# A change to a kernel

A Trainium2 kernel in Tile. Each change is traced through the code before it is run; then its result is given, and at the end why.

## The reference

~~~python
import numpy as np
import jax
import jax.numpy as jnp
def _softmax(x, axis=-1):
    return jax.nn.softmax(x, axis=axis)
def _gelu(x):
    return jax.nn.gelu(x, approximate=True)
def _silu(x):
    return jax.nn.silu(x)
def _sigmoid(x):
    return jax.nn.sigmoid(x)
def _layernorm(x, axis=-1, eps=1e-5):
    m = jnp.mean(x, axis=axis, keepdims=True)
    v = jnp.var(x, axis=axis, keepdims=True)
    return (x - m) / jnp.sqrt(v + eps)
def _scatter_add(tgt, idx, src, axis=0):
    return tgt.at[idx].add(src)
def _segment_sum(src, seg, n):
    return jax.ops.segment_sum(src, seg, n)
kernel_name = 'mk_adj_resnorm_d2_adj_256_068f74'
def setup_inputs(seed: int = 0):
    np.random.seed(seed)
    _w = jnp.asarray
    def _rec_inputs():
        import jax
        import jax.numpy as jnp
        _gk = jax.random.key(seed)
        x = -0.0005207 + 1.001 * jax.random.normal(jax.random.fold_in(_gk, 1), (2708, 256), jnp.float32)
        _w = (1.0 + jnp.arange(2708, dtype=jnp.float32)) ** -0.5
        _w = _w / _w.mean()
        _pij = jnp.clip(0.00590842 * _w[:, None] * _w[None, :], 0.0, 1.0)
        _a = jax.random.uniform(jax.random.fold_in(_gk, 2), (2708, 2708)) < _pij
        _a = jnp.logical_or(_a, jnp.eye(2708, dtype=bool))
        _af = _a.astype(jnp.float32)
        _af = _af * jax.random.uniform(jax.random.fold_in(_gk, 3), (2708, 2708), jnp.float32, 0.05, 1)
        adj = _af
        return x, adj
    x, adj = _rec_inputs()
    def _L0_gnn_setup():
        import jax, jax.numpy as jnp
        import numpy as np
        D_IN = 256
        D_ATTN = 64
        STEPS = 2
        TOP_P = 0.9
        TAU = 1.0
        LN_EPS = 1e-05
        N_NODES = 8192
        def _top_p_attention(X, W1, W2, W3):
            q = X @ W1.T @ W2.T
            k = X @ W3.T
            logits = q @ k.T / TAU
            probs = jax.nn.softmax(logits, axis=-1)
            idx = jnp.argsort(-probs, axis=-1)
            sp = jnp.take_along_axis(probs, idx, axis=-1)
            cs = jnp.cumsum(sp, axis=-1)
            keep_sorted = cs - sp < TOP_P
            rows = jnp.arange(probs.shape[0])[:, None]
            mask = jnp.zeros(probs.shape, dtype=bool).at[rows, idx].set(keep_sorted)
            A = probs * mask
            return A / jnp.maximum(A.sum(-1, keepdims=True), 1e-12)
        key = jax.random.key(seed)
        ks = jax.random.split(key, 8)
        N, d, da, steps = (N_NODES, D_IN, D_ATTN, STEPS)
        X = jax.random.normal(ks[0], (N, d), dtype=jnp.float32)
        S = jax.random.uniform(ks[1], (N, N), dtype=jnp.float32)
        W1 = jax.random.normal(ks[2], (da, d), dtype=jnp.float32) / np.sqrt(d)
        W2 = jax.random.normal(ks[3], (da, da), dtype=jnp.float32) / np.sqrt(da)
        W3 = jax.random.normal(ks[4], (da, d), dtype=jnp.float32) / np.sqrt(d)
        U1 = jax.random.normal(ks[5], (steps, d, d), dtype=jnp.float32) / np.sqrt(d)
        U2 = jax.random.normal(ks[6], (steps, d, d), dtype=jnp.float32) / np.sqrt(d)
        ln_g = jnp.ones((d,), dtype=jnp.float32)
        ln_b = jnp.zeros((d,), dtype=jnp.float32)
        return {'X': X, 'S': S, 'W1': W1, 'W2': W2, 'W3': W3, 'U1': U1, 'U2': U2, 'ln_g': ln_g, 'ln_b': ln_b}
    _L0_gnn_all = _L0_gnn_setup()
    _L0_gnn_in = {k: v for k, v in _L0_gnn_all.items() if k in ('W1', 'W2', 'W3', 'U1', 'U2', 'ln_g', 'ln_b', )}
    del _L0_gnn_all
    def _L1_gnn_setup():
        import jax, jax.numpy as jnp
        import numpy as np
        N = 4096
        IN_F = 256
        OUT_F = 64
        H = 4
        NEG_SLOPE = 0.2
        key = jax.random.key(seed)
        k1, k2, k3, k4 = jax.random.split(key, 4)
        x = jax.random.normal(k1, (N, IN_F), dtype=jnp.float32)
        adj = jax.random.randint(k2, (N, N), 0, 2).astype(jnp.float32)
        limW = float(np.sqrt(6.0 / (IN_F + OUT_F)))
        W = jax.random.uniform(k3, (H, IN_F, OUT_F), minval=-limW, maxval=limW, dtype=jnp.float32)
        lima = float(np.sqrt(6.0 / (2 * OUT_F + 1)))
        a = jax.random.uniform(k4, (H, 2 * OUT_F, 1), minval=-lima, maxval=lima, dtype=jnp.float32)
        return {'x': x, 'adj': adj, 'W': W, 'a': a}
    _L1_gnn_all = _L1_gnn_setup()
    _L1_gnn_in = {k: v for k, v in _L1_gnn_all.items() if k in ('W', 'a', )}
    del _L1_gnn_all
    return {
        "x": x,
        "adj": adj,
        "L0_gnn_W1": _L0_gnn_in["W1"],
        "L0_gnn_W2": _L0_gnn_in["W2"],
        "L0_gnn_W3": _L0_gnn_in["W3"],
        "L0_gnn_U1": _L0_gnn_in["U1"],
        "L0_gnn_U2": _L0_gnn_in["U2"],
        "L0_gnn_ln_g": _L0_gnn_in["ln_g"],
        "L0_gnn_ln_b": _L0_gnn_in["ln_b"],
        "L1_gnn_W": _L1_gnn_in["W"],
        "L1_gnn_a": _L1_gnn_in["a"],
    }
def reference(x, adj, L0_gnn_W1, L0_gnn_W2, L0_gnn_W3, L0_gnn_U1, L0_gnn_U2, L0_gnn_ln_g, L0_gnn_ln_b, L1_gnn_W, L1_gnn_a):
    import jax
    import jax.numpy as jnp
    def _L0_gnn_ref(X, S, W1, W2, W3, U1, U2, ln_g, ln_b):
        import jax, jax.numpy as jnp
        import numpy as np
        D_IN = 256
        D_ATTN = 64
        STEPS = 2
        TOP_P = 0.9
        TAU = 1.0
        LN_EPS = 1e-05
        N_NODES = 8192
        def _top_p_attention(X, W1, W2, W3):
            q = X @ W1.T @ W2.T
            k = X @ W3.T
            logits = q @ k.T / TAU
            probs = jax.nn.softmax(logits, axis=-1)
            idx = jnp.argsort(-probs, axis=-1)
            sp = jnp.take_along_axis(probs, idx, axis=-1)
            cs = jnp.cumsum(sp, axis=-1)
            keep_sorted = cs - sp < TOP_P
            rows = jnp.arange(probs.shape[0])[:, None]
            mask = jnp.zeros(probs.shape, dtype=bool).at[rows, idx].set(keep_sorted)
            A = probs * mask
            return A / jnp.maximum(A.sum(-1, keepdims=True), 1e-12)
        N = X.shape[0]
        R = S + jnp.eye(N, dtype=X.dtype)
        R = R / R.sum(-1, keepdims=True)
        Z = jnp.zeros_like(X)
        Xf = X
        Xa = X
        for n in range(STEPS):
            A = _top_p_attention(Xa, W1, W2, W3)
            Xf = R @ Xf
            Xa = A @ Xa
            Z = Z + Xf @ U1[n].T + Xa @ U2[n].T
        h = X + Z
        mu = h.mean(-1, keepdims=True)
        var = jnp.mean((h - mu) ** 2, axis=-1, keepdims=True)
        return (h - mu) / jnp.sqrt(var + LN_EPS) * ln_g + ln_b
    def _L1_gnn_ref(x, adj, W, a):
        import jax, jax.numpy as jnp
        import numpy as np
        N = 4096
        IN_F = 256
        OUT_F = 64
        H = 4
        NEG_SLOPE = 0.2
        n = x.shape[0]
        h, _, fo = W.shape
        Wh = jnp.einsum('nd,hdo->nho', x, W)
        a_src = a[:, :fo, 0]
        a_dst = a[:, fo:, 0]
        s_i = jnp.einsum('nho,ho->nh', Wh, a_src)
        s_j = jnp.einsum('nho,ho->nh', Wh, a_dst)
        e = jax.nn.leaky_relu(s_i[:, None, :] + s_j[None, :, :], NEG_SLOPE)
        idx = jnp.arange(n)
        adj_sl = adj.at[idx, idx].set(1.0)
        mask = (adj_sl != 0)[:, :, None]
        e_masked = jnp.where(mask, e, -jnp.inf)
        attention = jax.nn.softmax(e_masked, axis=1)
        h_prime = jnp.einsum('ijh,jho->iho', attention, Wh)
        return h_prime.reshape(n, h * fo)
    x = _layernorm(x + _L0_gnn_ref(x, adj, L0_gnn_W1, L0_gnn_W2, L0_gnn_W3, L0_gnn_U1, L0_gnn_U2, L0_gnn_ln_g, L0_gnn_ln_b), axis=-1)
    x = _layernorm(x + _L1_gnn_ref(x, adj, L1_gnn_W, L1_gnn_a), axis=-1)
    return x
~~~

## The kernel

This version passes the check below. Parts that the changes do not touch are left out, as marked.

~~~python
from contextlib import ExitStack
import concourse.bass as bass
import concourse.tile as tile
from concourse import mybir
from concourse.masks import make_identity
from concourse._compat import with_exitstack
F32 = mybir.dt.float32
BF16 = mybir.dt.bfloat16
I32 = mybir.dt.int32
AF = mybir.ActivationFunctionType
ALU = mybir.AluOpType
AX = mybir.AxisListType
PSUM = bass.MemoryType.PSUM
P = 128
TOP_P = 0.9
LN_EPS = 1e-5
NEG_SLOPE = 0.2
CHUNK = 512
# ... lines 19 to 46 left out
):
    nc = tc.nc
    N, D = x.shape
    DA = w1T.shape[1]
    STEPS = u1T.shape[0]
    H, _, FO = gat_w.shape
    DC = D // P
    NT = (N + P - 1) // P
    rows = [P] * 16 + [110] * 6
    assert sum(rows) == N and len(rows) == NT
    off = [sum(rows[:t]) for t in range(NT + 1)]
    chunks = [(c, min(CHUNK, N - c)) for c in range(0, N, CHUNK)]
    HT = NT // 2
    groups = []
    for t in range(NT):
        if groups and len(groups[-1]) < 4 and rows[groups[-1][0]] == rows[t]:
            groups[-1].append(t)
        else:
            groups.append([t])
    assert STEPS == 2 and DC == 2 and DA == 64 and H * FO == D
    const = ctx.enter_context(tc.tile_pool(name="const", bufs=1))
    small = ctx.enter_context(tc.tile_pool(name="small", bufs=4))
    def by_tile(dst, src, nt0=0, nt1=NT):
        t = nt0
        while t < nt1:
# ... lines 72 to 74 left out
            nc.sync.dma_start(
                dst[: rows[t], t - nt0 : u - nt0, :],
                src[off[t] : off[u]].rearrange("(t p) d -> p t d", p=rows[t]),
            )
            t = u
    xe = const.tile([P, NT, D + 1], F32, name="xe")
    nc.gpsimd.memset(xe[:, :, D : D + 1], 1.0)
# ... lines 82 to 89 stand in the diff
    kept = ctx.enter_context(tc.tile_pool(name="kept", bufs=1, space=bass.MemoryType.DRAM))
    vd = [kept.tile([P, D], F32, name=f"v_{t}") for t in range(NT)]
    bad = const.tile([1, 1], I32, name="bad")
    g_sb = const.tile([P, D], F32, name="g_sb")
    b_sb = const.tile([P, D], F32, name="b_sb")
    nc.scalar.dma_start(g_sb, ln_g.partition_broadcast(P))
    nc.scalar.dma_start(b_sb, ln_b.partition_broadcast(P))
    LATE = 4
    x_late = const.tile([P, LATE, D], F32, name="x_late")
    engines = {nc.tensor.engine, nc.scalar.engine, nc.vector.engine, nc.gpsimd.engine}
    def load_x(dst):
        step = 4
        for t0 in range(0, NT, step):
            by_tile(dst[:, t0:, 0:D], x, t0, min(t0 + step, NT))
    def layernorm(dst, src, m):
        st = small.tile([P, 6], F32, name="ln_st")
        nc.vector.bn_stats(st[:m], src)
# ... lines 107 to 119 stand in the diff
            nc.tensor.transpose(tp[:, c, :m], xe[:m, t, c * P : (c + 1) * P], ident[:m, :m])
        xT = pool.tile([P, DC, P], F32, name="xT")
        nc.scalar.copy(xT[:, :, :m], tp[:, 0:DC, :m])
        yield
        wp = room().rearrange("p a b -> p (a b)")
        for c in range(DC):
            nc.tensor.matmul(
                wp[:m, : D + 2 * H], xT[:, c, :m], wx[:, c, :],
                start=(c == 0), stop=(c == DC - 1),
            )
        nc.scalar.activation(sb[:m, t, :], wp[:m, D : D + H], AF.Exp)
        nc.scalar.activation(tj[:m, t, :], wp[:m, D : D + H], AF.Exp, scale=NEG_SLOPE - 1.0)
        nc.scalar.copy(s_src[:m, t, :], wp[:m, D + H : D + 2 * H])
        vt = pool.tile([P, D], F32, name="cs")
        for h in range(H):
            cols = slice(h * FO, (h + 1) * FO)
# ... lines 136 to 165 stand in the diff
    assert all(rows[t] == rows[span[0]] for span in spans for t in span)
    shared = [
        kept.tile([len(span) * H, rows[span[0]]], F32, name=f"shared{g}")
        for g, span in enumerate(spans)
    ]
    line = const.tile([GT * H, P], F32, name="line")
    def share(g, tr):
        span, m = spans[g], rows[spans[g][0]]
        k = len(span) * H
        nc.tensor.transpose(
            tr[:k, 0, :m],
            s_src[:m, span[0] : span[-1] + 1, :].rearrange("p t h -> p (t h)"), ident[:m, :m],
# ... lines 178 to 180 left out
    def spread(g, r):
        lines = shared[g].rearrange("(t h) m -> h t m", h=H)
# ... lines 183 to 189 left out
    def room(pool):
        return [
            pool.tile([P, N], F32, name="e")[:, : 2 * GW].rearrange("p (h i) -> p h i", h=2)
            for _ in range(2)
        ]
    def turned(e, m, n, pool, ps, copy):
        grp = groups[n]
        tr = ps.tile([P, 4, P], F32, name="tr")
        for q, t in enumerate(grp):
            nc.tensor.transpose(
                tr[: rows[t], q, :m], e[:m, off[t] : off[t + 1]], ident[:m, :m]
# ... lines 201 to 216 left out
    def general_layer0():
        with ExitStack() as l0:
            rowp = l0.enter_context(tc.tile_pool(name="rowp", bufs=2))
            w0 = l0.enter_context(tc.tile_pool(name="w0", bufs=1))
            w1_sb = w0.tile([P, DC, DA], F32, name="w1_sb")
            w3_sb = w0.tile([P, DC, DA], F32, name="w3_sb")
            w2_sb = w0.tile([P, DA], F32, name="w2_sb")
            u_sb = w0.tile([P, STEPS, 2, DC, D], F32, name="u_sb")
# ... lines 225 to 233 left out
            halves = w0.tile([P, NB], F32, name="halves")
            for k in range(NB):
                nc.gpsimd.memset(halves[:, k : k + 1], 2.0 ** (-k))
            keep = l0.enter_context(tc.tile_pool(name="keep", bufs=1))
            ep = l0.enter_context(tc.tile_pool(name="ep", bufs=2))
            wk = l0.enter_context(tc.tile_pool(name="wk", bufs=1))
            tpp = l0.enter_context(tc.tile_pool(name="tpp", bufs=4))
            adjp = l0.enter_context(tc.tile_pool(name="adjp", bufs=2))
            ps_lg = l0.enter_context(tc.tile_pool(name="ps_lg", bufs=2, space=PSUM))
            ps_tr = l0.enter_context(tc.tile_pool(name="ps_tr", bufs=2, space=PSUM))
            ps_ac = l0.enter_context(tc.tile_pool(name="ps_ac", bufs=2, space=PSUM))
            ps_sm = l0.enter_context(tc.tile_pool(name="ps_sm", bufs=2, space=PSUM))
            qT = keep.tile([P, N], F32, name="qT")
            kT = keep.tile([P, N], F32, name="kT")
            xf1 = keep.tile([P, NT, D], F32, name="xf1")
            xa1 = keep.tile([P, NT, D], F32, name="xa1")
            rinv = keep.tile([P, NT], F32, name="rinv")
            def project(s, t, src):
# ... lines 252 to 254 left out
                for c in range(DC):
                    nc.tensor.transpose(tp[:, c, :m], src[:m, c * P : (c + 1) * P], ident[:m, :m])
                xT = rowp.tile([P, DC, P], F32, name="xT")
                nc.scalar.copy(xT[:, :, :m], tp[:, :, :m])
                pj = ps_sm.tile([P, 3, P], F32, name="sm")
                for n, w in enumerate((w1_sb, w3_sb)):
                    for c in range(DC):
                        nc.tensor.matmul(
                            pj[lo:hi, n, :m], w[:, c, :], xT[:, c, :m],
# ... lines 264 to 290 left out
            def top_p(t, e, tau):
# ... lines 292 to 303 left out
                for k, j in enumerate(jumps):
# ... lines 305 to 310 left out
                    nc.vector.scalar_tensor_tensor(
                        cand[:m], hit[:m], down, cand[:m], op0=ALU.add, op1=ALU.mult
                    )
                bits = small.tile([P, NB], F32, name="bits")
                nc.vector.tensor_scalar(bits[:m], halves[:m], cand[:m], None, op0=ALU.mult)
                nc.vector.tensor_add(cand[:m], cand[:m], bits[:m, 1:2])
                for k in range(1, NB):
# ... lines 318 to 323 left out
                    nc.vector.scalar_tensor_tensor(
                        cand[:m], hit[:m], bits[:m, low : low + 1], cand[:m],
                        op0=ALU.subtract, op1=ALU.add,
# ... lines 327 to 332 left out
                same = wk.tile([P, N], BF16, name="same")
                n_same = small.tile([P, 1], F32, name="n_same")
                nc.vector.tensor_scalar(
                    same[:m], e[:m], theta[:m], None,
                    op0=ALU.is_equal, op1=ALU.add, accum_out=n_same[:m],
                )
                ntheta = small.tile([P, 1], F32, name="ntheta")
                nc.vector.tensor_scalar(ntheta[:m], theta[:m], -1.0, None, op0=ALU.mult)
                rth = small.tile([P, 1], F32, name="rth")
                nc.vector.reciprocal(rth[:m], theta[:m])
                above = small.tile([P, 1], F32, name="above")
                nc.vector.scalar_tensor_tensor(
                    above[:m], n_same[:m], ntheta[:m], mass[:m], op0=ALU.mult, op1=ALU.add
                )
                need = small.tile([P, 1], F32, name="need")
                nc.vector.tensor_sub(need[:m], tau[:m], above[:m])
                nc.vector.tensor_mul(need[:m], need[:m], rth[:m])
                nc.vector.tensor_scalar(need[:m], need[:m], 0.5, 1.0, op0=ALU.max, op1=ALU.add)
                count = wk.tile([P, N], F32, name="scr")
                nc.vector.tensor_tensor_scan(
                    count[:m], same[:m], same[:m], 0.0, op0=ALU.add, op1=ALU.max
# ... lines 354 to 357 left out
                nc.vector.scalar_tensor_tensor(
                    e[:m], same[:m], ntheta[:m], e[:m],
                    op0=ALU.mult, op1=ALU.add, accum_out=mass[:m],
                )
                rden = small.tile([P, 1], F32, name="rden")
                nc.vector.reciprocal(rden[:m], mass[:m])
                return rden
            def attend(t, e, rden, cur, dst):
                m = rows[t]
                ac = ps_ac.tile([P, CHUNK], F32, name="ac")
                def turn_next(n):
                    return turned(e, m, n, tpp, ps_tr, nc.scalar.copy) if n < len(groups) else None
                weigh(ac[:m, :D], turn_next(0), m, lambda j: cur[: rows[j], j, 0:D], turn_next)
                nc.scalar.activation(dst, ac[:m, :D], AF.Copy, scale=rden[:m])
            def walk(s, t, dst):
                m = rows[t]
                blk = adjp.tile([P, NT, P], F32, name="blk")
                by_tile(blk[:, :, :m], adjT[:, off[t] : off[t + 1]])
# ... lines 376 to 382 left out
                r = rinv[:m, t : t + 1]
                if s == 0:
                    rsum = small.tile([P, 1], F32, name="rsum")
                    nc.vector.tensor_scalar(rsum[:m], ac[:m, D : D + 1], 1.0, None, op0=ALU.add)
                    nc.vector.reciprocal(r, rsum[:m])
                own = rowp.tile([P, D], F32, name="own")
                nc.vector.tensor_add(own[:m], ac[:m, :D], cur[:m, t, 0:D])
                nc.vector.tensor_scalar(dst, own[:m], r, None, op0=ALU.mult)
            def finish(t, xf2, xa2):
                m = rows[t]
                terms = (xf1[:m, t, :], xa1[:m, t, :], xf2[:m], xa2[:m])
                yT = rowp.tile([P, STEPS * 2 * DC, P], F32, name="yT")
                for n in range(STEPS):
                    tp = ps_sm.tile([P, 2 * DC, P], F32, name="sm")
                    for k in range(2):
                        for c in range(DC):
                            nc.tensor.transpose(
                                tp[:, k * DC + c, :m],
                                terms[2 * n + k][:, c * P : (c + 1) * P], ident[:m, :m],
# ... lines 402 to 406 left out
                    nc.tensor.matmul(
                        zp[:m, :D], yT[:, n, :m], us[:, n, :],
                        start=(n == 0), stop=(n == STEPS * 2 * DC - 1),
                    )
# ... lines 411 to 421 stand in the diff
                cur = xe if s == 0 else xa1
                ahead = scores(s, 0)
                for t in range(NT):
                    m = rows[t]
# ... lines 426 to 430 left out
                    else:
                        xf = rowp.tile([P, D], F32, name="xf2")
                        xa = rowp.tile([P, D], F32, name="xa2")
# ... lines 434 to 438 left out
                    else:
                        finish(t, xf, xa)
            for t in range(NT):
                for _ in sources(t, rowp, lambda: ps_tr.tile([P, 4, P], F32, name="tr")):
# ... lines 443 to 453 stand in the diff
            l0.enter_context(tc.tile_pool(name=name, bufs=bufs, space=PSUM))
            for name, bufs in (("ps_lg", 2), ("ps_wk", 1), ("ps_at", 1), ("ps_tr", 2))
        )
        HN = N // 2
# ... lines 458 to 461 left out
        u_sb = w0.tile([P, 2, DC, STEPS, D], F32, name="u_sb")
        wkqk = w0.tile([P, DC, 3, DA], F32, name="wkqk")
        tmp = heldp.tile([P, D], F32, name="xa1")
        w1_raw = tmp[:, 0:P].rearrange("p (c e) -> p c e", c=DC)
        w2_sb = tmp[:DA, P : P + DA]
        w1_sb = heldp.tile([P, D], F32, name="xa1")[:DA].rearrange("p (c d) -> p c d", c=DC)
# ... lines 468 to 471 left out
        xm = keep.tile([P, NT, D], F32, name="xm")
# ... lines 473 to 476 left out
        def constant(name, value, width=1, pool=w0):
# ... lines 478 to 484 left out
        ones = constant("ones", 1.0, 1, const)
        place = w0.tile([P, 8], F32, name="place")
        for k in range(8):
            nc.gpsimd.memset(place[:, k : k + 1], float(k))
        facts = [
            [
                constant(f"fact{s}{k}", v, NT, const)
                for k, v in enumerate((1.0, 1.0, 0.0, float(sorted_[s]), 0.0))
            ]
            for s in range(STEPS)
        ]
        wants = const.tile([P, NT, SEGS], F32, name="wants")
# ... lines 497 to 510 stand in the diff
        nc.vector.tensor_copy(w1_sb, tr[:DA, 0:DC, :])
        for c in range(DC):
            tr = ps_tr.tile([P, 4, P], F32, name="tr")
            nc.tensor.matmul(
# ... lines 515 to 517 left out
        def project(s, c0, w, pj, xT, copy_q, copy_k):
            for lo, hi, h in ((c0, min(c0 + w, HN), 0), (max(c0, HN), c0 + w, 1)):
# ... lines 520 to 523 left out
                for c in range(DC):
                    nc.tensor.matmul(
                        pj[:, at], wkqk[:, c, h : h + 2].rearrange("p h e -> p (h e)"),
                        xT[:, c, at], start=(c == 0), stop=(c == DC - 1),
                    )
                copy_k(kT[s][here, lo - h * HN : hi - h * HN], pj[here, at])
                copy_q(qT[there, lo:hi], pj[there, at])
                nc.gpsimd.dma_start(qT[here, lo:hi], qT[there, lo:hi])
        def turn(src, m, tp, copy, xT=None):
            if xT is None:
                xT = rowp.tile([P, DC, P], F32, name="xT")
            for c in range(DC):
                nc.tensor.transpose(
                    tp[:, c, :m], src[:m, c * P : (c + 1) * P], ident[:m, :m]
# ... lines 538 to 540 left out
        def scores(s, t):
            m = rows[t]
            cols = slice(off[t], off[t + 1])
            e = ep.tile([P, N], F32, name="e")
            halves = e.rearrange("p (h n) -> p h n", h=2)
            zp = small.tile([P, 3], F32, name="zp")
            for n, (c0, w) in enumerate(pieces):
                lg = ps_lg.tile([P, 2, CHUNK], F32, name="lg")
                for h in range(2):
                    part = slice(h * DA, (h + 1) * DA)
                    nc.tensor.matmul(
                        lg[:m, h, :w], qT[part, cols], kT[s][part, c0 : c0 + w],
# ... lines 553 to 558 left out
                if n == 1:
                    yield
# ... lines 561 to 566 left out
        def new(name, m):
            return small.tile([P, 1], F32, name=name)[:m]
        def tally(t, e, rth, func, name):
            m = rows[t]
            acc = new(name, m)
            junk = wk.tile([P, HN], F32, name="junk").bitcast(BF16)
# ... lines 573 to 576 left out
        def survey(t, e, z, tau):
# ... lines 578 to 580 left out
            nc.gpsimd.tensor_scalar(
                y, y, LN2 / 2.0 ** 23, -127.0 * LN2, op0=ALU.mult, op1=ALU.add
            )
            nc.gpsimd.tensor_scalar(
                slope, y, -GUESS[2], -GUESS[1], op0=ALU.mult, op1=ALU.add
            )
            yield
# ... lines 588 to 590 left out
            nc.gpsimd.tensor_scalar(pos, sign, 0.5, N / 2 + 0.5, op0=ALU.mult, op1=ALU.add)
            nc.gpsimd.tensor_tensor(pos, pos, minus1[:m], op=ALU.pow)
            nc.gpsimd.tensor_mul(kept, tau, rth)
            yield
            over = tally(t, e, rth, AF.Relu, "over")
            yield
            nc.gpsimd.tensor_sub(kept, kept, over)
            nc.gpsimd.tensor_scalar(g, kept, -STEP[0], STEP[1], op0=ALU.mult, op1=ALU.add)
            nc.gpsimd.tensor_mul(g, g, pos)
            nc.gpsimd.tensor_scalar(g, g, 1.0 + STEP[0], STEP[3], op0=ALU.add, op1=ALU.min)
            nc.gpsimd.tensor_scalar(g, g, STEP[2], None, op0=ALU.max)
            nc.gpsimd.tensor_tensor(g, g, power[:m], op=ALU.pow)
            nc.gpsimd.tensor_mul(rth1, rth, g)
            sign = tally(t, e, rth1, AF.Sign, "sign")
            yield
            over = tally(t, e, rth1, AF.Relu, "over")
            yield
            return rth1, sign, over
        def bound(t, e, z, tau, rth, sign, over):
# ... lines 610 to 625 left out
            low, rest = new("low", m), new("rest", m)
# ... lines 627 to 642 left out
        def settle(s, t, e, cand, tau):
            m = rows[t]
            want = sorted_[s]
            _, nxt, most, above, left = (f[:m, t : t + 1] for f in facts[s])
            nc.vector.tensor_reduce(most, cand[:, :, 7], axis=AX.X, op=ALU.max)
            flat = cand.rearrange("p n k -> p (n k)")
# ... lines 649 to 706 left out
        def search(s, t):
            e, z, tau = yield from scores(s, t)
            if s:
                seen = yield from survey(t, e, z, tau)
                src, rest = bound(t, e, z, tau, *seen)
            else:
                src, rest = e, tau
# ... lines 714 to 717 left out
        def walks():
            queue = [
# ... lines 720 to 722 left out
            def load(s, t, j0, j1):
                m = rows[t]
                blk = adjp.tile([P, NT - HT, P], F32, name="blk")
                by_tile(blk[:, :, :m], adjT[:, off[t] : off[t + 1]], j0, j1)
                return blk
            ahead = load(*queue[0])
            for n, (s, t, j0, j1) in enumerate(queue):
                m = rows[t]
                cur, w = (xe, D + 1) if s == 0 else (xm, D)
                while s and unfinished:
                    yield True
                blk = ahead
                if n + 1 < len(queue):
                    ahead = load(*queue[n + 1])
                if j0 == 0:
                    ac = ps_wk.tile([P, CHUNK], F32, name="walk")
                    if s and t >= NT - LATE:
                        ca = x_late[:, t - NT + LATE, :]
                    else:
                        ca = finp.tile([P, D], F32, name="ca", bufs=4)
                    if s:
                        cb = finp.tile([P, D], F32, name="cb")
                        nc.sync.dma_start(ca[:m], x[off[t] : off[t + 1], :])
                        nc.sync.dma_start(cb[:m], c2[t][:m])
                        if t in c3:
                            assert t in stored
                            held[t] = finp.tile([P, D], F32, name="cc")
                            nc.sync.dma_start(held[t][:m], c3[t][:m])
                    else:
                        nc.sync.dma_start(ca[:m], c1[t][:m])
                for j in range(j0, j1):
# ... lines 754 to 757 left out
                    if j == NT - 1:
                        doing.append(after_walk0(t, ac, ca) if s == 0 else finish(t, ac, ca, cb))
                        next(doing[-1])
                    yield j == NT - 1
        def after_walk0(t, ac, ca):
            m = rows[t]
            unfinished.add(t)
            r = rinv[:m, t : t + 1]
            xf = rowp.tile([P, D + 1], F32, name="xf")
            nc.vector.tensor_add(xf[:m], ac[:m, : D + 1], xe[:m, t, :])
            nc.vector.reciprocal(r, xf[:m, D : D + 1])
            yield
            nc.gpsimd.tensor_scalar(xf[:m, :D], xf[:m, :D], r, None, op0=ALU.mult)
            nc.gpsimd.tensor_add(xm[:m, t, :], xf[:m, :D], ca[:m])
            unfinished.remove(t)
        pair = []
        def after_attention0(t, xa):
            m = rows[t]
            yield
            if t % 2 == 0:
                pair[:] = [rowp.tile([P, DC, 2 * P], F32, name="xT2", bufs=1)]
# ... lines 779 to 782 left out
            yield
            if t % 2:
                pj = ps_tr.tile([P, 4, P], F32, name="tr").rearrange("p a b -> p (a b)")
                project(1, off[t - 1], 2 * m, pj, both, nc.scalar.copy, nc.scalar.copy)
                yield
            terms2(t, xT)
        def terms1(t, xT):
# ... lines 790 to 796 left out
            cs = rowp.tile([P, D], F32, name="cs")
# ... lines 798 to 800 left out
        def terms2(t, xT):
# ... lines 802 to 808 left out
            cs = rowp.tile([P, D], F32, name="cs")
            nc.scalar.copy(cs[:m], cy[:m, 0:D])
            nc.scalar.copy(ba[:m, t, :], cy[:m, D : 2 * D])
            nc.gpsimd.dma_start(c2[t][:m], cs[:m])
        def finish(t, ac, ca, cb):
            m = rows[t]
            xt = xe[:m, t, 0:D]
            xw = rowp.tile([P, D], F32, name="xw")[:m]
            nc.vector.tensor_add(xw, ac[:m, :D], xm[:m, t, :])
            yield
            nc.scalar.activation(xw, xw, AF.Copy, scale=rinv[:m, t : t + 1])
            while t not in held:
                yield
# ... lines 822 to 827 stand in the diff
                yield from sources(t, rowp, lambda: ps_tr.tile([P, 4, P], F32, name="tr"))
        going, doing, unfinished, stored = [], [], set(), set()
        ready, held = {}, {}
        stream = walks()
        owed = [0]
        def advance(parts):
            for g in list(parts):
                if next(g, parts) is parts:
                    parts.remove(g)
        def slot(spend, begin=None):
            advance(going)
            if begin and begin[1] < NT:
                going.append(search(*begin))
# ... lines 841 to 848 left out
        def step(s, cur, spend):
            first = None
            for t in range(NT):
# ... lines 852 to 856 left out
                if s and t == NT - 1:
                    ahead.extend(room(ep))
                    spread(0, ahead)
                def between(n):
                    last = n == len(groups) - 1
                    if last:
                        xa = heldp.tile([P, D], F32, name="xa1")
                        nc.scalar.activation(xa[:m], ac[:m, :D], AF.Copy, scale=rden)
                        if s and t in c3:
                            nc.gpsimd.dma_start(c3[t][:m], xa[:m])
                            stored.add(t)
                        elif s:
                            held[t] = xa
                        else:
                            doing.append(after_attention0(t, xa))
                    slot(spend[n], (s, t + 3) if n == len(groups) - 2 else None)
                def turn_next(n):
# ... lines 874 to 876 left out
                    return turned(ready[u][0], rows[u], n % len(groups), tpp, ps_tr, nc.scalar.copy)
                first = weigh(
                    ac[:m, :D], first or turn_next(0), m,
# ... lines 880 to 882 left out
        def layer1_weights():
            tmp = wk.tile([P, N], F32, name="scr")
            wg = tmp[:, 0 : DC * D].rearrange("p (c h o) -> p c h o", c=DC, h=H)
            ga = tmp[:, DC * D : DC * D + 2 * D].rearrange("p (h o) -> p h o", h=H)
            pr = tmp[:, DC * D + 2 * D : DC * D + 3 * D].rearrange("p (h o) -> p h o", h=H)
# ... lines 888 to 895 left out
            for c in range(DC):
                nc.gpsimd.tensor_copy(wx[:, c, 0:D], wg[:, c].rearrange("p h o -> p (h o)"))
                for k in range(2):
                    lo = FO * (1 - k)
                    nc.vector.tensor_mul(pr, wg[:, c], ga[:, :, lo : lo + FO])
                    nc.vector.tensor_reduce(
                        wx[:, c, D + k * H : D + (k + 1) * H], pr, axis=AX.X, op=ALU.add
                    )
        x_turned = ba.rearrange("p t d -> p (t d)")[:, : DC * N].rearrange(
            "p (c n) -> p c n", c=DC
        )
        for grp in groups:
            k = rows[grp[0]]
            w, c0 = k * len(grp), off[grp[0]]
            tp = ps_lg.tile([P, 2, CHUNK], F32, name="lg")
            for c in range(DC):
                for q, t in enumerate(grp):
                    nc.tensor.transpose(
                        tp[:, c, q * k : (q + 1) * k], xm[:k, t, c * P : (c + 1) * P],
                        ident[:k, :k],
# ... lines 916 to 919 left out
            pj = ps_lg.tile([P, 2, CHUNK], F32, name="lg")[:, 0]
            project(0, c0, w, pj, xT, nc.scalar.copy, nc.vector.tensor_copy)
        with tc.manual_schedule(engines=engines):
            for n in range(10):
                slot(0, (0, n // 4) if n in (0, 4, 9) else None)
                for t in range(n * NT // 10, (n + 1) * NT // 10):
                    terms1(t, x_turned[:, :, off[t] : off[t + 1]])
# ... lines 927 to 932 left out
                    slot(SPEND_BETWEEN, None if n else (1, t))
                    if (t, n) == (2, 2):
                        break
            step(1, ba, SPEND_1)
# ... lines 937 to 943 stand in the diff
                ok, more = good[:, s, :], small.tile([P, NT], F32, name="more")
                nc.vector.tensor_tensor(ok, most, nxt, op=ALU.is_le)
                nc.vector.scalar_tensor_tensor(
# ... lines 947 to 957 stand in the diff
                    nc.vector.tensor_mul(more, more, above)
# ... lines 959 to 964 stand in the diff
                else:
                    nc.vector.tensor_add(more, above, left)
# ... lines 967 to 972 stand in the diff
                nc.vector.scalar_tensor_tensor(
                    ok, z, Z_HIGH, ok, op0=ALU.is_lt, op1=ALU.mult
                )
            total = small.tile([P, 1], F32, name="total")
# ... lines 977 to 983 stand in the diff
        l0.close()
# ... lines 985 to 999 stand in the diff
        def neighbours(g, j):
            k = rows[j]
            i0, i1 = off[spans[g][0]], off[spans[g][-1] + 1]
            bar = adjp.tile([P, NT - HT, P], F32, name="blk")
# ... lines 1004 to 1014 stand in the diff
            cols = slice(off[t] - off[spans[g][0]], off[t + 1] - off[spans[g][0]])
            for q in range(2):
                nc.tensor.transpose(u[:m, q, :], val[:, q, cols], ident)
            nc.tensor.transpose(u[:m, 2, :], den[:, cols], ident)
            rden = small.tile([P, H], F32, name="rden")
            nc.vector.reciprocal(
                rden[:m], u[:m, 2, :].rearrange("p (h o) -> p h o", h=H)[:, :, 0]
# ... lines 1022 to 1028 stand in the diff
            else:
                for h in range(H):
                    nc.scalar.activation(
                        res[:m, h, :], sums[:, h, :], AF.Copy, scale=rden[:m, h : h + 1]
                    )
            yield
# ... lines 1035 to 1054 stand in the diff
            spread(0, r)
        order = [
            (g, n, j) for g in range(len(spans))
            for n, j in enumerate(range(NT) if g else first)
        ]
        cuts = []
        for span in spans:
            gw = off[span[-1] + 1] - off[span[0]]
            cuts.append([(c, min(CHUNK, gw - c)) for c in range(0, gw, CHUNK)])
        targets, masks, probs, acc = {0: r}, {}, {}, {}
        def mask(n):
            if n < len(order):
                g, _, j = order[n]
                if g == 0:
                    nc.sync.dma_start(
                        v[j][: rows[j]].rearrange("p h o -> p (h o)"), vd[j][: rows[j]]
                    )
                masks[n] = neighbours(g, j)
        def weights(n):
# ... lines 1074 to 1080 stand in the diff
                        pt[:k, :gw], targets[g][h // 2][:k, h % 2, :gw], tj[:k, j, h : h + 1],
                        bar, op0=ALU.max, op1=ALU.mult,
                    )
        def values(n, heads):
            g, at, j = order[n]
            k, at = rows[j], dict(start=(at == 0), stop=(at == NT - 1), skip_group_check=True)
            for c, (c0, w) in enumerate(cuts[g]):
                for h in heads:
                    q = h % 2
                    nc.tensor.matmul(
                        acc[h // 2][c][q * FO : (q + 1) * FO, :w],
                        v[j][:k, h, :], probs[n][h][:k, c0 : c0 + w], **at,
                    )
        def denominators(n):
            g, at, j = order[n]
            k, at = rows[j], dict(start=(at == 0), stop=(at == NT - 1), skip_group_check=True)
            for c, (c0, w) in enumerate(cuts[g]):
                for h in range(H):
                    nc.tensor.matmul(
                        acc[2][c][h * 32 : (h + 1) * 32, :w],
                        sb[:k, j, h : h + 1].to_broadcast([k, 32]),
                        probs[n][h][:k, c0 : c0 + w], **at,
                    )
# ... lines 1104 to 1111 stand in the diff
        weights(0)
# ... lines 1113 to 1119 stand in the diff
                if next(part, running) is running:
                    running.remove(part)
            if rest and i >= 2 and i % 2 == 0:
                running.append(settle(*rest.pop(0)[:4], aux(), False))
                next(running[-1])
            if i == NT // 2 and g + 1 < len(spans):
                share(g + 1, aux())
                if g % 2:
                    targets[g + 1] = room(ep)
                else:
                    targets[g + 1] = [rp.tile([P, 2, GW], F32, name=f"r{q}") for q in range(2)]
                spread(g + 1, targets[g + 1])
            if i == 0:
                acc = [
                    [ps_v.tile([P, CHUNK], F32, name=f"acc{k}_{c}") for c in range(len(cuts[g]))]
# ... lines 1135 to 1137 left out
            last = i == NT - 1
            if last:
                val = pp.tile([P, 2, GW], F32, name="val")
                den = pp.tile([P, GW], F32, name="den")
            for k in range(2):
                values(n, (2 * k, 2 * k + 1))
                if last:
                    for c, (c0, w) in enumerate(cuts[g]):
                        copy = nc.scalar.copy if c == 0 else nc.vector.tensor_copy
                        copy(val[:, k, c0 : c0 + w], acc[k][c][:, :w])
            denominators(n)
            if last:
# ... lines 1150 to 1159 stand in the diff
                if next(part, running) is running:
                    running.remove(part)
            if rest:
                u = homes.pop(0).rearrange("p (h m) -> p h m", h=H) if homes else aux()
                running.append(settle(*rest.pop(0), u, True))
                next(running[-1])
        l1.close()
    with ExitStack() as both:
        adjp = both.enter_context(tc.tile_pool(name="adjp", bufs=3))
        ep = both.enter_context(tc.tile_pool(name="ep", bufs=3))
# ... lines 1170 to 1173 left out
    with tc.If(flag > 0):
        general_layer0()
        with ExitStack() as again:
            adjp = again.enter_context(tc.tile_pool(name="adjp", bufs=3))
            ep = again.enter_context(tc.tile_pool(name="ep", bufs=3))
# ... lines 1179 to 1194 left out
def kernel(**inputs):
# ... lines 1196 to 1198 left out
    from concourse import mybir as _mybir
    from concourse.bass_utils import run_bass_kernel_spmd as _run
    nc = _bacc.Bacc("TRN2", target_bir_lowering=False, num_devices=1)
    arrays, args = {}, []
    for name, source, order in _ARGS:
# ... lines 1204 to 1206 left out
        args.append(
            nc.dram_tensor(
# ... lines 1209 to 1213 left out
    args.append(nc.dram_tensor("out_0_dram", shape, dt, kind="ExternalOutput").ap())
# ... lines 1215 to 1218 left out
~~~

## The check

Each version is built for the chip and then run in the instruction-level simulator with its race detector on. The run must end, and the outputs must be finite and agree with the reference within bounds. A version can fail by a data race, a semaphore race, a deadlock, NaN or inf, wrong values, a read of memory that it has not written, or a refusal by the build. The simulator fills memory that was never written with NaN and refuses most reads of bytes that still belong to an earlier tile. Tile gives a tile its slot at its first write; tiles of one tag take their slots in the order in which the code first writes them, while other ready work may be reordered; a deadlock over slots is found when the kernel is built.

## Change 1, to the kernel above

~~~diff
--- before.py
+++ after.py
@@ -82,8 +82,6 @@
     wx = const.tile([P, DC, D + 2 * H], F32, name="wx")
     ident = const.tile([P, P], F32, name="ident")
     make_identity(nc, ident)
-    offdiag = const.tile([P, P], F32, name="offdiag")
-    nc.vector.tensor_scalar(offdiag, ident, -1.0, 1.0, op0=ALU.mult, op1=ALU.add)
     minus_half = const.tile([P, 1], F32, name="minus_half")
     nc.gpsimd.memset(minus_half, -0.5)
     sb, tj, s_src = (const.tile([P, NT, H], F32, name=k) for k in ("sb", "tj", "s_src"))
@@ -107,13 +105,14 @@
         mv = small.tile([P, 2], F32, name="ln_mv")
         nc.vector.bn_aggr(mv[:m], st[:m])
         ve = small.tile([P, 1], F32, name="ln_ve")
-        nc.gpsimd.tensor_scalar(ve[:m], mv[:m, 1:2], LN_EPS, None, op0=ALU.add)
+        nc.vector.tensor_scalar(ve[:m], mv[:m, 1:2], LN_EPS, None, op0=ALU.add)
         rs = small.tile([P, 1], F32, name="ln_rs")
         nc.gpsimd.tensor_tensor(rs[:m], ve[:m], minus_half[:m], op=ALU.pow)
+        yield
         nc.vector.tensor_scalar(
             dst, src, mv[:m, 0:1], rs[:m], op0=ALU.subtract, op1=ALU.mult
         )
-    def sources(t, pool, room):
+    def sources(t, pool, room, queue=nc.sync):
         m = rows[t]
         tp = room()
         for c in range(DC):
@@ -136,30 +135,16 @@
             nc.scalar.activation(
                 vt[:m, cols], wp[:m, cols], AF.Copy, scale=sb[:m, t, h : h + 1]
             )
-        nc.sync.dma_start(vd[t][:m], vt[:m])
+        queue.dma_start(vd[t][:m], vt[:m])
     def norms(t, xt):
         m = rows[t]
         hh = xe[:m, t, 0:D]
-        for last in range(2):
-            st = small.tile([P, 6], F32, name="ln_st")[:m]
-            mv = small.tile([P, 2], F32, name="ln_mv")[:m]
-            nc.vector.bn_stats(st, hh)
-            nc.vector.bn_aggr(mv, st)
-            yield
-            ve = small.tile([P, 1], F32, name="ln_ve")[:m]
-            rs = small.tile([P, 1], F32, name="ln_rs")[:m]
-            nc.gpsimd.tensor_scalar(ve, mv[:, 1:2], LN_EPS, None, op0=ALU.add)
-            nc.gpsimd.tensor_tensor(rs, ve, minus_half[:m], op=ALU.pow)
-            yield
-            nc.vector.tensor_scalar(
-                hh, hh, mv[:, 0:1], rs, op0=ALU.subtract, op1=ALU.mult
-            )
-            yield
-            if not last:
-                nc.gpsimd.tensor_mul(hh, hh, g_sb[:m])
-                nc.gpsimd.tensor_add(hh, hh, b_sb[:m])
-                nc.gpsimd.tensor_add(hh, hh, xt[:m])
-                yield
+        yield from layernorm(hh, hh, m)
+        nc.gpsimd.tensor_mul(hh, hh, g_sb[:m])
+        nc.gpsimd.tensor_add(hh, hh, xt[:m])
+        yield
+        yield from layernorm(hh, hh, m)
+        yield
     GT = 8
     spans = [list(range(g, min(g + GT, NT))) for g in range(0, NT, GT)]
     GW = GT * rows[0]
@@ -411,11 +396,11 @@
                 xt = xe[:m, t, 0:D]
                 hh = rowp.tile([P, D], F32, name="hh")
                 nc.vector.tensor_add(hh[:m], zp[:m, :D], xt)
-                layernorm(hh[:m], hh[:m], m)
+                list(layernorm(hh[:m], hh[:m], m))
                 nc.vector.tensor_mul(hh[:m], hh[:m], g_sb[:m])
                 nc.vector.tensor_add(hh[:m], hh[:m], b_sb[:m])
                 nc.vector.tensor_add(hh[:m], hh[:m], xt)
-                layernorm(xt, hh[:m], m)
+                list(layernorm(xt, hh[:m], m))
             for t in range(NT):
                 project(0, t, xe[:, t, 0:D])
             for s in range(STEPS):
@@ -443,11 +428,11 @@
                     pass
     def fast_layer0(ep, adjp):
         l0 = ExitStack()
-        heldp, finp, rowp, w0, keep, sortp, tpp, wk = (
+        heldp, finp, rowp, w0, keep, tpp, sortp, keepb, wk = (
             l0.enter_context(tc.tile_pool(name=name, bufs=bufs))
             for name, bufs in (
                 ("heldp", HELD), ("finp", 2), ("rowp", 2), ("w0", 1), ("keep", 1),
-                ("sortp", 1), ("tpp", 3), ("wk", 1),
+                ("tpp", 3), ("sortp", 1), ("keepb", 1), ("wk", 1),
             )
         )
         ps_lg, ps_wk, ps_at, ps_tr = (
@@ -497,14 +482,14 @@
         haves = const.tile([P, NT, SEGS], F32, name="haves")
         nc.gpsimd.memset(wants, 0.0)
         nc.gpsimd.memset(haves, 0.0)
-        ba = keep.tile([P, NT, D], F32, name="ba")
-        rinv = keep.tile([P, NT], F32, name="rinv")
+        ba = keepb.tile([P, NT, D], F32, name="ba")
         qT = keep.tile([P, N], F32, name="qT")
         dram = l0.enter_context(tc.tile_pool(name="dram", bufs=1, space=bass.MemoryType.DRAM))
         c1 = [dram.tile([P, D], F32, name=f"c1_{t}") for t in range(NT)]
         c2 = [dram.tile([P, D], F32, name=f"c2_{t}") for t in range(NT)]
         c3 = {t: dram.tile([P, D], F32, name=f"c3_{t}") for t in range(NT - WAITING)}
         kT = [wk.tile([P, HN], F32, name="junk"), keep.tile([P, HN], F32, name="kT1")]
+        rinv = keep.tile([P, NT], F32, name="rinv")
         tr = ps_tr.tile([P, 4, P], F32, name="tr")
         for c in range(DC):
             nc.tensor.transpose(tr[:DA, c, :], w1_raw[:, c, :], ident)
@@ -822,6 +807,7 @@
             nc.gpsimd.tensor_add(xt, ca[:m], cb[:m])
             nc.gpsimd.tensor_add(xt, xt, xw)
             nc.gpsimd.tensor_add(xt, xt, held.pop(t)[:m])
+            nc.gpsimd.tensor_add(ca[:m], ca[:m], b_sb[:m])
             if t < NT - LATE:
                 yield
                 yield from norms(t, ca)
@@ -937,7 +923,7 @@
             owed[0] = 0
             while doing:
                 slot(NT)
-        def verdict(pt):
+        def verdict(room):
             good = small.tile([P, 2, NT], F32, name="good")
             for s, r in enumerate(sorted_):
                 z, nxt, most, above, left = facts[s]
@@ -947,11 +933,13 @@
                     ok, nxt, 0.0, ok, op0=ALU.is_gt, op1=ALU.mult
                 )
                 if s:
+                    yield
                     nc.vector.tensor_tensor(wants, wants, haves, op=ALU.min)
                     nc.vector.tensor_reduce(more, wants, axis=AX.X, op=ALU.max)
                     nc.vector.scalar_tensor_tensor(
                         ok, more, 8.0, ok, op0=ALU.is_le, op1=ALU.mult
                     )
+                    yield
                     nc.vector.tensor_tensor(more, most, nxt, op=ALU.is_equal)
                     nc.vector.tensor_add(above, above, left)
                     nc.vector.tensor_scalar(above, above, float(r), None, op0=ALU.is_lt)
@@ -959,6 +947,7 @@
                     nc.vector.scalar_tensor_tensor(
                         ok, more, 0.0, ok, op0=ALU.is_equal, op1=ALU.mult
                     )
+                    yield
                     nc.vector.scalar_tensor_tensor(
                         ok, left, float(r), ok, op0=ALU.is_lt, op1=ALU.mult
                     )
@@ -967,6 +956,7 @@
                     nc.vector.scalar_tensor_tensor(
                         ok, more, float(r), ok, op0=ALU.is_equal, op1=ALU.mult
                     )
+                yield
                 nc.vector.scalar_tensor_tensor(
                     ok, z, Z_LOW, ok, op0=ALU.is_gt, op1=ALU.mult
                 )
@@ -977,7 +967,10 @@
             nc.vector.tensor_reduce(
                 total, good.rearrange("p s t -> p (s t)"), axis=AX.X, op=ALU.add
             )
+            yield
+            pt = room()[0:1, 0, 0:1]
             nc.tensor.matmul(pt, total, ones, start=True, stop=True)
+            yield
             nc.vector.tensor_scalar(
                 bad, pt, -1.0, float(2 * NT * P), op0=ALU.mult, op1=ALU.add
             )
@@ -985,15 +978,16 @@
         return ahead, verdict
     def layer1(ep, adjp, r=None, verdict=None):
         l1 = ExitStack()
-        pp, rp, pj, keep = (
+        pp, pj, keep, rp = (
             l1.enter_context(tc.tile_pool(name=name, bufs=bufs))
-            for name, bufs in (("pp", 2), ("rp", 1), ("pj", 2), ("keep1", 1))
+            for name, bufs in (("pp", 2), ("pj", 1), ("keep1", 1), ("rp", 1))
         )
+        DEEP = 2
         ps_u = l1.enter_context(tc.tile_pool(name="ps_u", bufs=2, space=PSUM))
         ps_v = l1.enter_context(tc.tile_pool(name="ps_v", bufs=1, space=PSUM))
         first = list(range(GT, NT - LATE)) + list(range(GT)) + list(range(NT - LATE, NT))
         v = {}
-        for t in reversed(first):
+        for t in first:
             v[t] = keep.tile([P, H, FO], F32, name=f"v{t}")
         def aux():
             return ps_u.tile([P, H, P], F32, name="aux")
@@ -1004,11 +998,10 @@
             bar = bar.rearrange("p t d -> p (t d)")[:k, : i1 - i0]
             nc.sync.dma_start(bar, adjT[off[j] : off[j + 1], i0:i1])
             nc.scalar.activation(bar, bar, AF.Sign)
+            nc.scalar.activation(bar, bar, AF.Square)
             if j in spans[g]:
                 own = bar[:, off[j] - i0 : off[j + 1] - i0]
-                nc.gpsimd.tensor_mul(own, own, offdiag[:k, :k])
-                nc.gpsimd.tensor_add(own, own, ident[:k, :k])
-            nc.scalar.activation(bar, bar, AF.Square)
+                nc.vector.tensor_tensor(own, own, ident[:k, :k], op=ALU.max)
             return bar
         def settle(g, t, val, den, u, last):
             m = rows[t]
@@ -1022,7 +1015,7 @@
             )
             res = pp.tile([P, H, FO], F32, name="res", bufs=3)
             sums = u[:m, 0:2, :].rearrange("p q (h o) -> p (q h) o", h=2)
-            if last:
+            if last and t % 2:
                 nc.vector.tensor_tensor(
                     res[:m], sums, rden[:m].unsqueeze(2).to_broadcast([m, H, FO]), op=ALU.mult
                 )
@@ -1035,20 +1028,13 @@
             flat = res[:m].rearrange("p h o -> p (h o)")
             nc.gpsimd.tensor_add(flat, flat, xe[:m, t, 0:D])
             yield
-            st = small.tile([P, 6], F32, name="ln_st")[:m]
-            mv = small.tile([P, 2], F32, name="ln_mv")[:m]
-            nc.vector.bn_stats(st, flat)
-            nc.vector.bn_aggr(mv, st)
-            ve = small.tile([P, 1], F32, name="ln_ve")[:m]
-            rs = small.tile([P, 1], F32, name="ln_rs")[:m]
-            nc.gpsimd.tensor_scalar(ve, mv[:, 1:2], LN_EPS, None, op0=ALU.add)
-            nc.gpsimd.tensor_tensor(rs, ve, minus_half[:m], op=ALU.pow)
-            yield
             o = pp.tile([P, D], F32, name="o")[:m]
-            nc.vector.tensor_scalar(
-                o, flat, mv[:, 0:1], rs, op0=ALU.subtract, op1=ALU.mult
-            )
-            nc.sync.dma_start(out[off[t] : off[t + 1], :], o)
+            yield from layernorm(o, flat, m)
+            if last:
+                nc.sync.dma_start(out[off[t] : off[t + 1], :], o)
+                return
+            yield
+            nc.scalar.dma_start(out[off[t] : off[t + 1], :], o)
         if r is None:
             share(0, aux())
             r = room(ep)
@@ -1074,7 +1060,7 @@
             if n < len(order):
                 g, _, j = order[n]
                 k, gw = rows[j], off[spans[g][-1] + 1] - off[spans[g][0]]
-                probs[n] = [pj.tile([P, GW], F32, name=f"pt{h}") for h in range(H)]
+                probs[n] = [pj.tile([P, GW], F32, name=f"pt{h}_{n % DEEP}") for h in range(H)]
                 bar = masks.pop(n)
                 for h, pt in enumerate(probs[n]):
                     nc.vector.scalar_tensor_tensor(
@@ -1104,8 +1090,10 @@
             del probs[n]
         def prepared(t):
             yield from norms(t, x_late[:, t - NT + LATE, :])
-            yield from sources(t, pp, aux)
+            yield from sources(t, pp, aux, nc.scalar)
         late = [prepared(t) for t in range(NT - LATE, NT)] if verdict else []
+        if verdict:
+            late.append(verdict(aux))
         rest, running = [], []
         mask(0)
         mask(1)
@@ -1113,7 +1101,7 @@
         for n, (g, i, j) in enumerate(order):
             span = spans[g]
             mask(n + 2)
-            for part in late[: n + 1]:
+            for part in late[:2]:
                 if next(part, late) is late:
                     late.remove(part)
             for part in list(running):
@@ -1150,10 +1138,9 @@
                 for c, (c0, w) in enumerate(cuts[g]):
                     copy = nc.scalar.copy if c == 0 else nc.vector.tensor_copy
                     copy(den[:, c0 : c0 + w], acc[2][c][:, :w])
-                assert not rest and not late
+                assert not rest
                 rest = [(g, t, val, den) for t in span]
-            if verdict and (g, i) == (1, 3 * NT // 4 + 1):
-                verdict(aux()[0:1, 0, 0:1])
+        assert not late
         homes = [ps_v.tile([P, CHUNK], F32, name=f"acc{k}_{c}") for k in range(2) for c in range(2)]
         while rest or running:
             for part in list(running):
~~~

### Trace

1. Hunks in order.
 - `offdiag` (const, 512 B per partition) goes.
 - `layernorm` gains a `yield`, so it becomes a generator; its `ve` add moves to VectorE. `sources` gains `queue`.
 - `norms` calls `layernorm` twice and drops the `b_sb` add.
 - `general_layer0` wraps both calls in `list(...)`.
 - Layer-0 pools are reordered; `ba` moves from `keep` to new `keepb`; `rinv` is created later.
 - `finish` adds `b_sb` to `ca`.
 - `verdict(room)` becomes a generator with its own `aux` PSUM tile.
 - Layer-1 pools are reordered; `pj` goes from 2 bufs to 1 with tags `pt{h}_{n % DEEP}`; the `v` creation order changes.
 - `neighbours` replaces the two GpSimd ops with a VectorE max after Square.
 - `settle` splits its scaling by `t % 2`, uses `layernorm`, and stores non-last rows through the scalar queue.
 - `late[:2]` replaces `late[: n + 1]`; `verdict` joins `late`; asserts move.

2. Generator conversion. A bare call to `layernorm` would now emit nothing. The printed callers are the two `list(layernorm(...))`, two `yield from layernorm(hh, hh, m)` and `yield from layernorm(o, flat, m)`; all consume it. A caller in left-out lines cannot be excluded.

3. Arithmetic of the moved bias. Old: `hh*g + b + x`. New: `hh*g + xt[:m]`, where `xt` is `ca`. `finish` first runs `nc.gpsimd.tensor_add(xt, ca[:m], cb[:m])`, and only later `tensor_add(ca[:m], ca[:m], b_sb[:m])`. Does the bias leak into the pre-norm sum? No: that sum read `ca` before the update, and Tile orders the write after the read. For t = 18..21 the add sits before `if t < NT - LATE`, so `x_late` carries the bias into `prepared`. The general path keeps its own `b_sb` add.

4. `ln_*` tags, 4 slots. `mv` and `rs` live from allocation across one yield to the `tensor_scalar`. The old `norms` held `mv` across two. In layer 1, `late[:2]` starts two at once; a settle is added at most once per iteration, so only one sits in that phase. Two or three live tiles fit four slots. Operands: `mv[:m, 1:2]` and `ve` are fp32 SBUF, legal on VectorE; the GpSimd pow reads a `ve` written just before.

5. `late` by hand. `prepared` yields at layernorm, after the add, at layernorm, at the end of `norms`, and in `sources`; the sixth `next` ends it. Tiles 18 and 19 run at n = 0..5, tiles 20 and 21 at n = 6..11. `late[:2]` is a copy, so removal inside the loop skips nobody. `first` is 8..17, 0..7, 18..21, so tile 18 is position 18; `mask(n + 2)` loads its `v` at n = 16. Its `vd` was stored at n = 5, and tile 21's at n = 11, on the scalar queue. Is a sync load after a scalar store unordered? `vd` are Tile tiles, and Tile emits the semaphore on the store's completion, so the change of queue loses no order.

6. Slots in `sources` under lockstep. Both generators allocate `xT` (pp, 2 slots) at n = 4 and read it at n = 5; two fit. `tp` and `wp` come from `aux` (2 slots), and each is finished before its generator yields. At n = 11 two `wp` are followed by `share(1, aux())`; every earlier reader is already issued, so no wait points forward. `cs` is written and stored within one step.

7. `verdict` as the fifth entry. Yields: one for s = 0, four for s = 1, one after `total`, one after the matmul. It runs at n = 12..19: the matmul at n = 18, the read of `pt` at n = 19. `pt` therefore holds one `aux` slot across a yield. Could a later aux request wait on it while VectorE is stuck? During g = 0 `rest` is empty, the `share` was at i = 11, and all `prepared` ended at n = 11, so no other request falls at n = 18. `late` is empty after n = 19, which satisfies `assert not late` after the loop. Its inputs `facts`, `wants`, `haves`, `ones` are in `const`, and `good`, `more`, `total` in `small`; none dies at `l0.close()`. `bad` is written in g = 0, earlier than before. The matmul out is the same [1, 1] slice as in the old call.

8. `neighbours`. Sign then Square gives 0 or 1; max with `ident[:k, :k]` puts 1 on the diagonal and keeps the other values. The old form gave the same. Both inputs start at partition 0, so the hazard the Trainium skill describes for VectorE inputs starting in different quadrants is absent. `bar` has 3 slots: at iteration n, `mask(n + 2)` needs the slot of n − 1, whose `weights` reads came earlier. VectorE now waits for that DMA and Square, but both depend only on earlier work, so no circle forms.

9. `pj`. Eight tags with one slot each replace four with two: 8 × 4 KiB either way. Trip 0 uses `_0`, trip 1 `_1`, trip 2 `_0` again. `weights(n + 1)` ahead of the matmuls of n reuses the slot of n − 1, whose `denominators` were already issued. The last trip, n = 65, uses `_1` alike.

10. `settle`. `res` has 3 slots. In the final loop settle k writes `res` at trip k, adds at k+1, takes statistics at k+2 and normalises at k+3, before the new settle of trip k+3 allocates: three live, as before. For non-last settles one starts every two trips, so the extra yield before the scalar store keeps at most two `o` live, matching its 2 slots. Starts at i = 2..16 finish by i = 21. For even `t` in the last group the ACT branch reads PSUM `sums[:, h, :]` with a [m, 1] scale, the form the non-last path already used; ACT and VectorE share PSUM only through tile-tracked `u`.

11. Layer-0 rings. A `finish` now reaches `sources` sooner, so could `rowp` tags clash? `xT` is still held over just one yield and `ca`, with 4 slots, is released sooner. Two finishes begun in different slots overlap in at most two `xT`. The scheduling lines of `slot` are left out, so this is bounded only as far as printed.

12. Space. `ba` (22 × 256 × 4 = 22528 B) only changes pool, layer-1 sizes are unchanged, and `offdiag` frees 512 B. Reordered pools change which layer-1 bytes overlay which layer-0 ones. Does any layer-0 tile still have a reader after `l0.close()`? `while doing: slot(NT)` drains the finishes, and the deferred work reads `x_late`, `xe` and const tiles, so pool reuse has no forward wait.

13. Weighing. No step ended in a fault. The riskiest new access is the `pt` slot kept over a yield in `verdict`; `late[:2]`, which puts that matmul at n = 18 when no other `aux` is asked for, closes it. Residual doubt lies in left-out callers of `layernorm` or `offdiag` and in the layer-0 slot timing. The version is expected to pass.

Verdict before the run: it passes the check (chance of passing: 87 in 100).

### Result

The version passed the check. It also gave the right result on a Trainium2 chip.

## Why change 1 passed

A near version produced NaN or inf:

~~~text
NonfiniteError: dt.float32@tr_10275_set+256:[[512, 110], [1, 4]]_acted has 1 nonfinite elements, 0.22727272727272727%
~~~

From that version to this one:

~~~diff
--- before.py
+++ after.py
@@ -105,8 +105,9 @@
         mv = small.tile([P, 2], F32, name="ln_mv")
         nc.vector.bn_aggr(mv[:m], st[:m])
+        ve = small.tile([P, 1], F32, name="ln_ve")
+        nc.vector.tensor_scalar(ve[:m], mv[:m, 1:2], LN_EPS, None, op0=ALU.add)
         rs = small.tile([P, 1], F32, name="ln_rs")
-        nc.vector.tensor_scalar(
-            rs[:m], mv[:m, 1:2], LN_EPS, -0.5, op0=ALU.add, op1=ALU.mult
-        )
+        nc.gpsimd.tensor_tensor(rs[:m], ve[:m], minus_half[:m], op=ALU.pow)
+        yield
         nc.vector.tensor_scalar(
             dst, src, mv[:m, 0:1], rs[:m], op0=ALU.subtract, op1=ALU.mult
@@ -139,10 +140,9 @@
         m = rows[t]
         hh = xe[:m, t, 0:D]
-        layernorm(hh, hh, m)
+        yield from layernorm(hh, hh, m)
         nc.gpsimd.tensor_mul(hh, hh, g_sb[:m])
         nc.gpsimd.tensor_add(hh, hh, xt[:m])
         yield
-        yield
-        layernorm(hh, hh, m)
+        yield from layernorm(hh, hh, m)
         yield
     GT = 8
@@ -397,9 +397,9 @@
                 hh = rowp.tile([P, D], F32, name="hh")
                 nc.vector.tensor_add(hh[:m], zp[:m, :D], xt)
-                layernorm(hh[:m], hh[:m], m)
+                list(layernorm(hh[:m], hh[:m], m))
                 nc.vector.tensor_mul(hh[:m], hh[:m], g_sb[:m])
                 nc.vector.tensor_add(hh[:m], hh[:m], b_sb[:m])
                 nc.vector.tensor_add(hh[:m], hh[:m], xt)
-                layernorm(xt, hh[:m], m)
+                list(layernorm(xt, hh[:m], m))
             for t in range(NT):
                 project(0, t, xe[:, t, 0:D])
@@ -1030,5 +1030,5 @@
             yield
             o = pp.tile([P, D], F32, name="o")[:m]
-            layernorm(o, flat, m)
+            yield from layernorm(o, flat, m)
             if last:
                 nc.sync.dma_start(out[off[t] : off[t + 1], :], o)
@@ -1102,5 +1102,5 @@
             span = spans[g]
             mask(n + 2)
-            for part in late[:1]:
+            for part in late[:2]:
                 if next(part, late) is late:
                     late.remove(part)
~~~

The easiest place to break is the shared `layernorm`. Every normalised row depends on `nc.gpsimd.tensor_tensor(rs[:m], ve[:m], minus_half[:m], op=ALU.pow)`, with `minus_half` set to -0.5, so `rs` is (var + eps) to the power -0.5.

The near version had `op0=ALU.add, op1=ALU.mult` with -0.5 there. That makes `rs` equal to -0.5·(var + eps): negative, and growing with the variance. For variance v the normalised rows get a standard deviation of about 0.5·v·√v instead of 1, and `norms` applies this twice. The rule comes from the code and the reference.

The message fits the next consumer. A `tr` tile read at offset 256 (D), over 110 rows and 4 columns (H), matches `wp[:m, D : D + H]` in `sources`. One bad element of 440 is the printed 0.227 %. Two activations read that slice, `AF.Exp` plain and with `scale=NEG_SLOPE - 1.0`; the message does not say which. Likely an oversized score overflowed, since no printed line subtracts a maximum first.

The `Exp` lines also stand in the passing kernel; unit-variance rows protect them. Since `layernorm` now holds a `yield`, each printed caller must consume it: `yield from layernorm(hh, hh, m)` and `list(layernorm(...))` do.

The trace in hindsight. The forecast was right. Steps 2 and 4 touch the deciding place: step 2 shows that every printed caller consumes the generator, step 4 that `pow` reads the fresh `ve`. Neither states that `pow` with -0.5 is what keeps the scores small enough for `Exp`, so the numeric risk was passed over; step 13 put the greatest risk on the `pt` slot instead. The counts hold: six `next` calls per `prepared`, eight for `verdict` at n = 12..19, 22528 B for `ba`. Step 11 rested on the left-out lines of `slot`, and step 2 left unseen callers open. The pass settles step 11, since a deadlock over slots is found when the kernel is built; it settles step 2 for the simulator only on the paths that this run took, and the correct chip result shows the kernel also works there.

To carry over. When a shared normalisation helper is rewritten, check that its scale is still the reciprocal square root before any unshifted `Exp` downstream, and, if it became a generator, that each caller consumes it.
